# A change to a kernel

A Trainium2 kernel in raw Bass. Each change is traced through the code before it is run; then its result is given, and at the end why.

## The inputs

From the reference program:

~~~python
kernel_name = 'mk_conv_seq_d4_conv_nchw384_r2_b30434'
~~~

The reference program's inputs, by name, type and shape:

~~~text
x: float32 [2, 192, 112, 112]
L0_conv_qkv_w: float32 [192, 576]
L0_conv_proj_w: float32 [192, 192]
L0_conv_proj_b: float32 [192]
L0_conv_ln1_g: float32 [192]
L0_conv_ln1_b: float32 [192]
L0_conv_ln2_g: float32 [192]
L0_conv_ln2_b: float32 [192]
L0_conv_fc1_w: float32 [192, 768]
L0_conv_fc1_b: float32 [768]
L0_conv_fc2_w: float32 [768, 192]
L0_conv_fc2_b: float32 [192]
L1_conv_fusion_w: float32 [192, 384]
L1_conv_fusion_b: float32 [192]
L1_conv_ln_w: float32 [192]
L1_conv_ln_b: float32 [192]
L2_conv_dw_w: float32 [192, 1, 7, 7]
L2_conv_dw_b: float32 [192]
L2_conv_ln_w: float32 [192]
L2_conv_ln_b: float32 [192]
L2_conv_w1: float32 [192, 768]
L2_conv_b1: float32 [768]
L2_conv_grn_gamma: float32 [768]
L2_conv_grn_beta: float32 [768]
L2_conv_w2: float32 [768, 192]
L2_conv_b2: float32 [192]
L3_conv_w_lk: float32 [192, 1, 13, 13]
L3_conv_w_b0: float32 [192, 1, 5, 5]
L3_conv_w_b1: float32 [192, 1, 7, 7]
L3_conv_w_b2: float32 [192, 1, 7, 7]
L3_conv_w_b3: float32 [192, 1, 3, 3]
L3_conv_w_b4: float32 [192, 1, 3, 3]
L3_conv_w_b5: float32 [192, 1, 3, 3]
L3_conv_bn_gamma: float32 [7, 192]
L3_conv_bn_beta: float32 [7, 192]
L3_conv_bn_mean: float32 [7, 192]
L3_conv_bn_var: float32 [7, 192]
~~~

## The kernel

This version passes the check below. Parts that the changes do not touch are left out, as marked.

~~~python
import concourse.bass as bass
from concourse import mybir
from contextlib import ExitStack
F32 = mybir.dt.float32
F32R = mybir.dt.float32r
ALU = mybir.AluOpType
ACT = mybir.ActivationFunctionType
AX = mybir.AxisListType
C = 192
KC = 2
CH = C // KC
HID = 4 * C
MC = HID // 128
IMG, BY, BX = 2, 14, 7
HW = 112
PER = BY * BX
NB = IMG * PER
NP = NB // 2
NS = IMG * BY
# ... lines 20 to 22 left out
GP = 40
GROWS = 32
GSZ = GROWS * GP
# ... lines 26 to 28 left out
RLO = [11 - (side // 2 + 3) for side in SIDES]
RUN = [(rows - 1) * GP + 32 for rows in NROWS]
class Step:
    def __init__(self, g, j, unroll):
        self.g, self.j, self.unroll = g, j, unroll
# ... lines 34 to 37 left out
    def back(self, lag):
        return Step(self.g, self.j - lag, self.unroll)
# ... lines 40 to 47 left out
    def reached(self, k):
        return not self.fixed or self.n >= k
    def inside(self, count):
        return not self.fixed or 0 <= self.n < count
    def buf(self, ring):
        return self.j % ring
    def pair(self):
        return Step(self.g, self.j // 2, self.unroll // 2)
    def turn(self, ring):
        return self.g * (self.unroll // ring) + self.j // ring
def run_steps(eng, count, unroll, head, lag, body):
    assert (count - head) % unroll == 0
    for j in range(head):
        body(Step(0, j, unroll))
    with eng.Fori(0, (count - head) // unroll) as g:
        for j in range(unroll):
            body(Step(g, head + j, unroll))
    for j in range(count, count + lag):
        body(Step(0, j, unroll))
def at_hand(eng, value):
    return value if isinstance(value, int) else eng.snap(eng.to_reg(value))
def view(ap, dims, shift=0):
    return bass.AP(ap.tensor, ap.offset + shift, [list(ap.ap[0])] + [list(d) for d in dims])
# ... lines 71 to 74 left out
class Scope:
    def __init__(self, nc, tag, stack):
        self.nc, self.tag, self.stack = nc, tag, stack
    def sb(self, name, shape, dtype=F32):
        return self.stack.enter_context(self.nc.sbuf_tensor(f"{self.tag}_{name}", shape, dtype))
    def parts(self, name, shape):
        return self.sb(name + "_hi", shape, F32R), self.sb(name + "_lo", shape, F32R)
    def sem(self, name):
        return self.nc.alloc_semaphore(f"{self.tag}_{name}")
    def sems(self, name, n):
        return [self.sem(f"{name}{i}") for i in range(n)]
def prepare(nc, a, d, stack):
# ... lines 87 to 98 left out
    zrow = s.sb("zrow", [CH, KC, HW])
    padded = [[s.sb(f"pad{i}{h}", [CH, KC, GSZ]) for h in range(2)] for i in range(2)]
    loaded, var_ok, inv_ok, zeroed, built, biased, stored, chain, cleared = (
        s.sem(x) for x in ("loaded", "var_ok", "inv_ok", "zeroed", "built", "biased", "stored", "chain", "cleared"))
    nload = len(taps) + 1 + 4
    with nc.Block() as block:
        @block.sync
        def _(sp):
            for t, name in zip(wt, taps):
                sp.dma_start(t[:, :, :, :], a["L3_conv_" + name].rearrange("(k p) o y x -> p k (o y) x", k=KC)).then_inc(loaded, 16)
            sp.dma_start(w7[:, :, :, :], a["L2_conv_dw_w"].rearrange("(k p) o y x -> p k (o y) x", k=KC)).then_inc(loaded, 16)
            for i, name in enumerate(("gamma", "beta", "mean", "var")):
                sp.dma_start(bn[:, i, :, :], a["L3_conv_bn_" + name].rearrange("(k p) j -> p k j", k=KC)).then_inc(loaded, 16)
# ... lines 112 to 126 stand in the diff
            nc.gpsimd.memset(half[:, :, :], -0.5).then_inc(cleared, 1)
            for i in range(2):
                for h in range(2):
                    nc.gpsimd.memset(padded[i][h][:, :, :], 0.0).then_inc(cleared, 1)
            pool.wait_ge(loaded, 16 * nload)
            nc.gpsimd.tensor_scalar(bn[:, 3], bn[:, 3], 1e-5, None, ALU.add).then_inc(var_ok, 1)
            pool.wait_ge(var_ok, 1)
            pool.wait_ge(cleared, 1)
            nc.gpsimd.tensor_tensor(inv[:, :, :], bn[:, 3], half[:, :, :], ALU.pow).then_inc(inv_ok, 1)
        @block.vector
        def _(dve):
            done = [0]
            def then(ins):
                done[0] += 1
                ins.then_inc(chain, 1)
                dve.wait_ge(chain, done[0])
            dve.wait_ge(loaded, 16 * nload)
            dve.wait_ge(inv_ok, 1)
            dve.wait_ge(cleared, 5)
            then(nc.vector.tensor_tensor(inv[:, :, :], inv[:, :, :], bn[:, 0], ALU.mult))
            then(nc.vector.tensor_tensor(shift[:, :, :], inv[:, :, :], bn[:, 2], ALU.mult))
            then(nc.vector.tensor_tensor(shift[:, :, :], bn[:, 1], shift[:, :, :], ALU.subtract))
            nc.vector.reduce_sum(bias[:, :], shift[:, :, :], AX.X).then_inc(biased, 1)
            for k in range(KC):
                then(nc.vector.tensor_scalar(merged[:, k], wt[0][:, k], inv[:, k, 0:1], None, ALU.mult))
# ... lines 152 to 155 left out
            for i, (src, n_taps) in enumerate(((w7, 7), (merged, KW))):
                off = (KW - n_taps) // 2
                for h in range(2):
                    for k in range(KC):
# ... lines 160 to 164 left out
                        if h:
                            n = 6 - off
                            first = view(src[:, k, 0, 0:1], [[-n_taps, n_taps], [-1, n]], (n_taps - 1) * n_taps + n - 1)
# ... lines 168 to 174 left out
XGROUP = 48
EXPANSIONS = 2 * 2 * 8 * (C // XGROUP)
def expand(eng, d, n, done):
# ... lines 178 to 180 left out
    src = bass.AP(taps.tensor, taps.offset + (RLO[i] + 7 - r) * GP + 7 + group * XGROUP * GSZ, [[GSZ, XGROUP], [-1, 8], [1, RUN[i]]])
    first = 64 * h + 8 * r
    eng.dma_start(d["wide"][i][group * XGROUP:(group + 1) * XGROUP, first:first + 8, :], src).then_inc(done, 16)
def attention(nc, a, d, X, PS, expanded, stack):
    s = Scope(nc, "att", stack)
    XR = 12
# ... lines 187 to 198 left out
    ve = s.sb("ve", [128, 2])
    rs = s.sb("rs", [128, 2])
    mhalf = s.sb("mhalf", [128, 2])
# ... lines 202 to 224 left out
    wloaded, ready, loaded = s.sem("wloaded"), s.sem("ready"), s.sems("loaded", 4)
# ... lines 226 to 231 left out
    READY = 4 + 4 * 2
    HEAD, LAG, U = 16, 9, 12
    with nc.Block() as block:
        @block.sync
        def _(sp):
# ... lines 237 to 246 left out
            def body(t):
                freed = at_hand(sp, t.n - XR + 1)
                if t.reached(4):
                    sp.wait_ge(q["stats"], t.n - 3)
                if t.reached(XR):
                    sp.wait_ge(q["resid"], freed)
                sp.dma_start(x[:, t.buf(XR), :], d["x"][bass.ds(t.n, 1)].rearrange("o p c -> (o p) c")).then_inc(loaded[t.buf(4)], 16)
# ... lines 254 to 258 left out
        def _(pool):
# ... lines 260 to 270 left out
            def body(t):
# ... lines 272 to 278 left out
                nc.gpsimd.tensor_scalar(ve[:, :], mv[:, both, 1], 1e-5, None, ALU.add).then_inc(q["var_ok"], 1)
# ... lines 280 to 282 left out
                nc.gpsimd.tensor_tensor(rs[:, :], ve[:, :], mhalf[:, :], ALU.pow).then_inc(q["rstd"], 1)
                reached, freed = at_hand(pool, u.n + 1), at_hand(pool, u.n)
# ... lines 285 to 293 left out
        def _(dve):
            done = [0]
# ... lines 296 to 360 left out
        def _(act):
            act.wait_ge(q["weights"], 1)
            act.wait_ge(ready, READY)
            def body(t):
# ... lines 365 to 390 left out
                if b.inside(NB):
# ... lines 392 to 394 left out
                    for w in range(2):
                        for e in range(2):
                            src = psV[64 * w:64 * w + 64, :].rearrange("p (e h c) -> p e h c", e=2, h=4)[:, e]
# ... lines 398 to 513 left out
class NormUp:
# ... lines 515 to 517 left out
        self.nc, self.X, self.eps, self.ring = nc, X, eps, ring
# ... lines 519 to 524 left out
        self.ve = s.sb("ve", [128, ring])
        self.rs = s.sb("rs", [128, ring])
# ... lines 527 to 533 left out
        self.q = {x: s.sem(x) for x in ("ready", "loaded", "w1_ready", "shift", "scaled", "high", "stats", "aggr", "var_ok", "rstd",
                                        "xn_ready", "xt", "h_high", "h_ready", "up", "gelu")}
    def load(self, eng, raw, w, b, g, shift):
        eng.dma_start(self.b1[:, :], b.rearrange("(m p) -> p m", m=MC)).then_inc(self.q["loaded"], 16)
        for at_, rows, slot in self.PACKED:
            eng.dma_start(raw[at_, slot, :], w[rows, :]).then_inc(self.q["loaded"], 16)
            for i, vector in enumerate((g, shift)):
                eng.dma_start(self.gb[at_, i, slot:slot + 1], vector[rows].rearrange("(p o) -> p o", o=1)).then_inc(self.q["loaded"], 16)
# ... lines 542 to 563 left out
            nc.vector.tensor_scalar(raw[:, k, :], raw[:, k, :], self.gb[:, 0, k:k + 1], None, ALU.mult).then_inc(q["scaled"], 1)
# ... lines 565 to 575 left out
        reached = at_hand(dve, b.n + 1)
# ... lines 577 to 579 left out
    def rstd(self, pool, b):
        nc, q = self.nc, self.q
        one = slice(b.buf(self.ring), b.buf(self.ring) + 1)
        pool.wait_ge(q["aggr"], b.n + 1)
        nc.gpsimd.tensor_tensor(self.ve[:, one], self.mv[:, b.buf(self.ring), 1:2], self.small[:, 0:1], ALU.add).then_inc(q["var_ok"], 1)
        pool.wait_ge(q["var_ok"], b.n + 1)
        if b.reached(self.ring):
            pool.wait_ge(q["xn_ready"], b.n - self.ring + 1)
        nc.gpsimd.tensor_tensor(self.rs[:, one], self.ve[:, one], self.small[:, 1:2], ALU.pow).then_inc(q["rstd"], 1)
    def normalize(self, dve, pair):
# ... lines 590 to 592 left out
        for b in pair.blocks():
            dve.wait_ge(q["rstd"], b.n + 1)
            one = b.buf(self.ring)
            nc.vector.tensor_scalar(self.xn[:, b.buf(2), :], at(self.X, b.n), self.mv[:, one, 0:1], self.rs[:, one:one + 1],
                                    ALU.subtract, ALU.mult).then_inc(q["xn_ready"], 1)
    def transpose(self, pe, pair, swapped=False):
# ... lines 599 to 609 left out
    def high(self, act, pair):
# ... lines 611 to 615 left out
        nc.scalar.activation(self.hb[0:64, pair.buf(2), :], self.psT[0:64, 256:512], ACT.Identity).then_inc(q["h_high"], 1)
    def low(self, dve, pair):
# ... lines 618 to 620 left out
        nc.vector.tensor_tensor(self.hb[64:128, pair.buf(2), :], self.psT[0:64, 256:512], as_f32(self.hb[0:64, pair.buf(2), :]),
                                ALU.subtract).then_inc(q["h_ready"], 1)
    def up(self, pe, pair):
# ... lines 624 to 627 left out
        for i in range(self.BANKS):
            if pair.reached(1):
                pe.wait_ge(q["gelu"], (pair.n - 1) * self.BANKS + i + 1)
            for e in range(2):
                m = slice((2 * i + e) * 128, (2 * i + e + 1) * 128)
# ... lines 633 to 635 left out
    def gelu(self, act, pair, hid):
        nc, q = self.nc, self.q
        for i in range(self.BANKS):
            act.wait_ge(q["up"], pair.n * self.BANKS + i + 1)
            for e in range(2):
                m = 2 * i + e
                last = nc.scalar.activation(hid[:, m, :], self.psU[i][:, e * 256:(e + 1) * 256], ACT.Gelu, bias=self.b1[:, m:m + 1])
            last.then_inc(q["gelu"], 1)
def mlp(nc, a, d, X, PS, stack):
    s = Scope(nc, "mlp", stack)
    n = NormUp(nc, s, X, PS, 1e-5, BX)
    w2 = s.sb("w2", [128, MC, C])
    b2 = s.sb("b2", [128, C])
    x1 = s.sb("x1", [128, 2, C])
    WIDE = HW + 2
# ... lines 651 to 663 stand in the diff
        def _(sp):
            n.load(sp, w1raw, a["L0_conv_fc1_w"], a["L0_conv_fc1_b"], a["L0_conv_ln2_g"], a["L0_conv_ln2_b"])
            sp.dma_start(w2[:, :, :], a["L0_conv_fc2_w"].rearrange("(m p) n -> p m n", m=MC)).then_inc(q["w2loaded"], 16)
            sp.dma_start(b2[:, :], a["L0_conv_fc2_b"].partition_broadcast(128)).then_inc(q["w2loaded"], 16)
            for img in range(IMG):
                with sp.Fori(0, BY // 2) as g:
# ... lines 670 to 678 stand in the diff
            n.constants(pool)
            pool.wait_ge(q["w2loaded"], 32)
            def body(t):
                p = t.back(5)
                if p.inside(NP):
                    for b in p.blocks():
                        reached = at_hand(pool, b.n + 1)
                        pool.wait_ge(q["w2loaded"], 32)
                        pool.wait_ge(q["x1_ready"], reached)
                        nc.gpsimd.tensor_copy(at(X, b.n), x1[:, b.buf(2), :]).then_inc(q["kept"], 1)
                p = t.back(1)
                if p.inside(NP):
                    for b in p.blocks():
                        pool.wait_ge(n.q["xn_ready"], b.n + 1)
                        nc.gpsimd.tensor_tensor(at(X, b.n), at(X, b.n), b2[:, :], ALU.add).then_inc(q["biased"], 1)
                if t.inside(NP):
                    for b in t.blocks():
                        n.rstd(pool, b)
            run_steps(pool, NP, U, HEAD, LAG, body)
        @block.vector
# ... lines 699 to 719 stand in the diff
                    n.normalize(dve, p)
                if t.inside(NP):
                    for b in t.blocks():
                        n.stats(dve, b)
# ... lines 724 to 729 stand in the diff
                        dve.wait_ge(q["x1t"], p.n)
                        dve.wait_ge(q["kept"], p.n * 2)
                    for b in p.blocks():
                        dve.wait_ge(q["down"], b.n + 1)
# ... lines 734 to 740 stand in the diff
            act.wait_ge(n.q["w1_ready"], 2)
            act.wait_ge(q["sides"], 1)
            def body(t):
                p = t.back(2)
                if p.inside(NP):
                    n.high(act, p)
                p = t.back(5)
                if p.inside(NP):
# ... lines 749 to 755 stand in the diff
                            last = nc.scalar.activation(dst, src, ACT.Identity)
                        last.then_inc(q["strip_ready"], 1)
                p = t.back(3)
                if p.inside(NP):
                    if p.reached(2):
                        act.wait_ge(q["down"], p.n * 2 - 2)
                    n.gelu(act, p, hid[:, p.buf(2)])
            run_steps(act, NP, U, HEAD, LAG, body)
        @block.tensor
        def _(pe):
            n.shift_bias(pe, w1raw)
            pe.wait_ge(q["w2loaded"], 32)
            def down(p, i):
                b = p.blocks()[i]
                pe.wait_ge(n.q["gelu"], p.n * n.BANKS + n.BANKS)
                if b.reached(2):
                    pe.wait_ge(q["x1_ready"], b.n - 1)
                for m in range(MC):
                    last = nc.tensor.matmul(psD[i], hid[:, p.buf(2), m, i * 128:(i + 1) * 128], w2[:, m, :], start=(m == 0), stop=(m == MC - 1))
                last.then_inc(q["down"], 1)
            def body(t):
                p = t.back(2)
                if p.inside(NP):
                    n.transpose(pe, p)
                p = t.back(4)
                if p.inside(NP):
                    down(p, 0)
                p = t.back(5)
                if p.inside(NP):
                    pe.wait_ge(q["x1_ready"], p.n * 2 + 2)
                    if p.reached(1):
                        pe.wait_ge(q["strip_ready"], p.n * 2)
# ... lines 788 to 790 left out
                    last.then_inc(q["x1t"], 1)
                p = t.back(3)
                if p.inside(NP):
                    n.up(pe, p)
                p = t.back(4)
                if p.inside(NP):
                    down(p, 1)
            run_steps(pe, NP, U, HEAD, LAG, body)
def sobel(nc, a, d, X, PS, stack):
    s = Scope(nc, "sobel", stack)
# ... lines 801 to 821 stand in the diff
        return view(edge[0:CH, t.buf(2), e, 0, 0:1], [[8, 8], [64, 2 * BX], [1, 8]])
    def per_block(i):
        return view(row[:, i, 0:1], [[0, BX], [1, C]])
    def rows8(ap):
        return ap.rearrange("p r (b c) -> p r b c", c=8)
    with nc.Block() as block:
        @block.sync
        def _(sp):
            sp.dma_start(wf[0:CH, :, :], a["L1_conv_fusion_wT"].rearrange("(k p) n -> p k n", p=CH)).then_inc(q["wloaded"], 16)
# ... lines 831 to 855 stand in the diff
            sp.wait_ge(q["stored"], 16 * NS)
        @block.gpsimd
# ... lines 858 to 877 stand in the diff
            for e in range(2 * KC):
                rows = CH + 1 if e == 0 else CH
                nc.vector.reduce_sum(mean[0:rows, e:e + 1], wf[0:rows, e, :], AX.X).then_inc(q["wsum"], 1)
            dve.wait_ge(q["wsum"], 2 * KC)
            for e in range(2 * KC):
                rows = CH + 1 if e == 0 else CH
                nc.vector.tensor_scalar(mean[0:rows, e:e + 1], mean[0:rows, e:e + 1], 1.0 / C, None, ALU.mult).then_inc(q["wmean"], 1)
            dve.wait_ge(q["wmean"], 2 * KC)
            for e in range(2 * KC):
# ... lines 887 to 899 stand in the diff
                nc.vector.tensor_tensor(in_blocks(t, KC + k), rows8(v[:, 2:10, :]), rows8(v[:, 0:8, :]), ALU.subtract).then_inc(q["ey"], 1)
# ... lines 901 to 949 stand in the diff
                pe.wait_ge(q["ey"], t.n * KC + KC)
                if t.reached(2):
                    pe.wait_ge(q["normed"], t.n * BX - BX)
                for j in range(BX):
                    for e in range(2 * KC):
                        rows = CH + 1 if e == 0 else CH
                        last = nc.tensor.matmul(psF(t, j), edge[0:rows, t.buf(2), e, j, :], wf[0:rows, e, :], start=(e == 0), stop=(e == 2 * KC - 1))
                    last.then_inc(q["fused"], 1)
            run_steps(pe, NS, U, HEAD, 0, body)
def depthwise(nc, tag, turn, q, loaded, wide, bias, X, PS, out, expanded, stack):
    s = Scope(nc, tag, stack)
    U, HEAD, R, G = 8, 8, 4, 4
    raw = s.sb("raw", [128, U, RUN[turn]])
    mats = s.sb("mats", [128, R, 2, 24, 16])
    xc = s.sb("xc", [128, R, IMG, BY, BX])
    xs = s.sb("xs", [128, R, IMG * BY, BX])
    brow = s.sb("brow", [128, C])
    res = s.sb("res", [128, 2, G, NB]) if out is not None else None
    first = turn * C
    held = slice(RLO[turn], RLO[turn] + NROWS[turn])
    stored = s.sems("stored", 2) if out is not None else None
    def ps(b):
        return PS[:, b.buf(4), 0:NB].rearrange("p (i y x) -> p i y x", i=IMG, y=BY)
    def toeplitz(b, shifted):
        return view(raw[:, b.buf(U), 0:1], [[GP, NROWS[turn]], [1, 16]], 16 * (1 - shifted))
    with nc.Block() as block:
        @block.sync
        def _(sp):
            sp.dma_start(brow[:, :], bias.partition_broadcast(128)).then_inc(q["bloaded"], 16)
            sp.wait_ge(expanded, 16 * EXPANSIONS)
            def body(t):
                b = t.ahead(first)
                if t.reached(U):
                    sp.wait_ge(q["mats_a"], b.n - U + 1)
                    sp.wait_ge(q["mats_b"], b.n - U + 1)
                src = wide[bass.ds(t.n, 1)].rearrange("o p g -> (o p) g")
                sp.dma_start(raw[:, b.buf(U), :], src).then_inc(loaded[b.buf(U)], 16)
            run_steps(sp, C, U, HEAD, 0, body)
        @block.gpsimd
        def _(pool):
            nc.gpsimd.memset(mats[:, :, :, :, :], 0.0).then_inc(q["cleared"], 1)
            nc.gpsimd.memset(xs[:, :, :, :], 0.0).then_inc(q["ready"], 1)
            pool.wait_ge(q["ready"], turn + 1)
            def body(t):
                b = t.ahead(first)
                reached = at_hand(pool, b.n - R + 1)
                pool.wait_ge(q["ready"], turn + 1)
                if b.reached(R):
                    pool.wait_ge(q["conv"], reached)
                for h in range(2):
                    if h:
                        pool.wait_ge(q["xs_half"], b.n + 1)
                    src = X[64 * h:64 * h + 64, :, bass.ds(t.n, 1)].rearrange("p (y x) o -> p y (x o)", x=BX)
                    dst = xs[64 * h:64 * h + 64, b.buf(R), :, :]
                    last = nc.gpsimd.tensor_copy(dst[:, :, h:h + BX - 1], src[:, :, 1 - h:BX - h])
                    if not h:
                        last.then_inc(q["xs_half"], 1)
                last.then_inc(q["xs_ready"], 1)
            run_steps(pool, C, U, HEAD, 0, body)
        @block.vector
        def _(dve):
            dve.wait_ge(q["cleared"], turn + 1)
            def body(t):
                b = t.ahead(first)
                if b.reached(R):
                    dve.wait_ge(q["conv"], b.n - R + 1)
                nc.vector.tensor_copy(xc[:, b.buf(R)].rearrange("p i y x -> p (i y x)"), X[:, :, bass.ds(t.n, 1)].rearrange("p b o -> p (b o)"))\
                    .then_inc(q["xc_ready"], 1)
                dve.wait_ge(loaded[b.buf(U)], b.turn(U) * 16 + 16)
                nc.vector.tensor_copy(mats[:, b.buf(R), 0, held, :], toeplitz(b, 0)).then_inc(q["mats_a"], 1)
            run_steps(dve, C, U, HEAD, 0, body)
        @block.scalar
        def _(act):
            act.wait_ge(q["bloaded"], 16 * (turn + 1))
            act.wait_ge(q["cleared"], turn + 1)
            def body(t):
# ... lines 1026 to 1036 left out
                src = PS[:, b.buf(4), 0:NB]
# ... lines 1038 to 1052 left out
        def _(pe):
            def body(t):
                b = t.ahead(first)
                pe.wait_ge(q["xc_ready"], b.n + 1)
                pe.wait_ge(q["xs_ready"], b.n + 1)
                pe.wait_ge(q["mats_a"], b.n + 1)
                pe.wait_ge(q["mats_b"], b.n + 1)
                if b.reached(4):
                    pe.wait_ge(q["result"], b.n - 3)
                src = (xc[:, b.buf(R)], xs[:, b.buf(R)].rearrange("p (i y) x -> p i y x", i=IMG))
                for i, (oy, sh) in enumerate(((0, 0), (0, 1), (-1, 0), (-1, 1), (1, 0), (1, 1))):
                    ylo, yhi = max(0, -oy), BY - max(0, oy)
                    m = mats[:, b.buf(R), sh, 8 * (1 - oy):8 * (1 - oy) + 8, :].rearrange("p r c -> p (r c)")
                    last = nc.tensor.matmul(ps(b)[:, :, ylo:yhi, :], m, src[sh][:, :, ylo + oy:yhi + oy, :], start=(i == 0), stop=(i == 5))
                last.then_inc(q["conv"], 1)
            run_steps(pe, C, U, HEAD, 0, body)
def hidden(nc, a, d, X, PS, ss, stack):
    s = Scope(nc, "hid", stack)
    HR = 3
# ... lines 1072 to 1074 left out
    squares = s.sb("squares", [128, MC, 256])
    part = s.sb("part", [128, 2, MC])
    q = {x: s.sem(x) for x in ("sq_dve", "sq_act", "ss")}
    stored = s.sems("stored", HR)
    U, HEAD, LAG = 6, 8, 5
    BY_ACT = 2
    with nc.Block() as block:
# ... lines 1082 to 1084 left out
            def body(p):
                sp.wait_ge(n.q["gelu"], p.n * n.BANKS + n.BANKS)
                for i, b in enumerate(p.blocks()):
                    sp.dma_start(d["hid"][bass.ds(b.n, 1)].rearrange("o p m t -> (o p) m t"), hid[:, p.buf(HR), :, i * 128:(i + 1) * 128])\
                        .then_inc(stored[p.buf(HR)], 16)
# ... lines 1090 to 1095 left out
            def body(t):
                p = t.back(5)
                if p.inside(NP):
                    pool.wait_ge(q["sq_dve"], p.n * 4 + 4)
                    pool.wait_ge(q["sq_act"], p.n * BY_ACT + BY_ACT)
                    nc.gpsimd.tensor_copy(at(ss, p.n), part[:, p.buf(2), :]).then_inc(q["ss"], 1)
                if t.inside(NP):
                    for b in t.blocks():
                        n.rstd(pool, b)
            run_steps(pool, NP, U, HEAD, LAG, body)
        @block.vector
        def _(dve):
            n.weights(dve, w1raw)
            def body(t):
# ... lines 1110 to 1119 left out
                if p.inside(NP):
# ... lines 1121 to 1125 left out
                    for m in range(MC - BY_ACT):
                        y = hid[:, p.buf(HR), m, :]
                        nc.vector.scalar_tensor_tensor(squares[:, m, :], y, 1.0, y, ALU.mult, ALU.mult,
                                                       accum_out=part[:, p.buf(2), m:m + 1]).then_inc(q["sq_dve"], 1)
            run_steps(dve, NP, U, HEAD, LAG, body)
        @block.scalar
        def _(act):
            act.wait_ge(n.q["w1_ready"], 2)
            def body(t):
# ... lines 1135 to 1138 left out
                if p.inside(NP):
# ... lines 1140 to 1144 left out
                    for j in range(BY_ACT):
                        m = MC - BY_ACT + j
                        nc.scalar.activation(squares[:, m, :], hid[:, p.buf(HR), m, :], ACT.Square,
                                             accum_out=part[:, p.buf(2), m:m + 1]).then_inc(q["sq_act"], 1)
# ... lines 1149 to 1159 left out
            def body(t):
                p = t.back(2)
                if p.inside(NP):
                    n.transpose(pe, p, swapped=True)
                p = t.back(3)
                if p.inside(NP):
                    n.up(pe, p)
            run_steps(pe, NP, U, HEAD, LAG, body)
def response_norm(nc, a, PS, ss, gain2, cvec, stack):
# ... lines 1169 to 1178 left out
    scale = s.sb("scale", [128, IMG, MC])
# ... lines 1180 to 1182 left out
    with nc.Block() as block:
# ... lines 1184 to 1190 left out
        def _(pool):
# ... lines 1192 to 1195 left out
            nc.gpsimd.tensor_tensor(gx[:, :, :], tot[:, :, :], phalf[:, :, :], ALU.pow).then_inc(g["gx"], 1)
# ... lines 1197 to 1206 left out
        def _(dve):
            done = [0]
            def then(ins):
                done[0] += 1
                ins.then_inc(g["chain"], 1)
                dve.wait_ge(g["chain"], done[0])
            nc.vector.reduce_sum(tot[:, :, :], ss[:, :, :].rearrange("p (i n) m -> p i m n", i=IMG), AX.X).then_inc(g["tot"], 1)
            dve.wait_ge(g["loaded"], 64)
            nc.vector.tensor_copy(beta[:, :, :], view(gbv[:, 1, 0:1], [[1, MC], [0, 128]])).then_inc(g["beta"], 1)
# ... lines 1216 to 1226 left out
def project(nc, a, d, X, PS, gain2, cvec, stack):
    s = Scope(nc, "down", stack)
    R = BX
# ... lines 1230 to 1232 left out
    q = {x: s.sem(x) for x in ("resid", "down", "out")}
    with nc.Block() as block:
        @block.sync
        def _(sp):
            def body(b):
                if b.reached(R):
                    sp.wait_ge(q["down"], b.n - R + 1)
                sp.dma_start(hid[:, b.buf(R)], d["hid"][bass.ds(b.n, 1)].rearrange("o p m t -> (o p) m t")).then_inc(hloaded[b.buf(R)], 16)
                if b.reached(R):
                    sp.wait_ge(q["out"], b.n - R + 1)
                sp.dma_start(x2[:, b.buf(R), :], d["x2"][bass.ds(b.n, 1)].rearrange("o p c -> (o p) c")).then_inc(xloaded[b.buf(R)], 16)
            run_steps(sp, NB, R, R, 0, body)
        @block.gpsimd
        def _(pool):
            def body(b):
                pool.wait_ge(xloaded[b.buf(R)], b.turn(R) * 16 + 16)
                nc.gpsimd.tensor_tensor(x2[:, b.buf(R), :], x2[:, b.buf(R), :], cvec[:, :], ALU.add).then_inc(q["resid"], 1)
            run_steps(pool, NB, R, R, 0, body)
        @block.vector
        def _(dve):
            def body(b):
                dve.wait_ge(q["resid"], b.n + 1)
                dve.wait_ge(q["down"], b.n + 1)
                nc.vector.tensor_tensor(at(X, b.n), PS[:, b.buf(R), 0:C], x2[:, b.buf(R), :], ALU.add).then_inc(q["out"], 1)
            run_steps(dve, NB, R, R, 0, body)
        @block.tensor
        def _(pe):
            for img in range(IMG):
                def body(b):
                    b = Step(b.g, b.j + img * PER, R)
                    pe.wait_ge(hloaded[b.buf(R)], b.turn(R) * 16 + 16)
                    if b.reached(R):
                        pe.wait_ge(q["out"], b.n - R + 1)
                    for m in range(MC):
                        last = nc.tensor.matmul(PS[:, b.buf(R), 0:C], hid[:, b.buf(R), m, :], gain2[:, img, m, :], start=(m == 0), stop=(m == MC - 1))
                    last.then_inc(q["down"], 1)
# ... lines 1269 to 1275 stand in the diff
    d["taps"] = nc.dram_tensor("scratch_taps", [2, 2, C, GSZ], F32, kind="Internal").ap()
    d["wide"] = [nc.dram_tensor(f"scratch_wide{i}", [C, 128, RUN[i]], F32, kind="Internal").ap() for i in range(2)]
    d["bias"] = nc.dram_tensor("scratch_bias", [C], F32, kind="Internal").ap()
    with ExitStack() as stack:
        stack.enter_context(nc.allow_non_contiguous_dma(reason="vectors of 192 to 768 elements, once"))
        prepare(nc, a, d, stack)
    with ExitStack() as whole:
        whole.enter_context(nc.allow_non_contiguous_dma(reason="vectors of 192 to 768 elements, once"))
        X = whole.enter_context(nc.sbuf_tensor("X", [128, NB, C], F32))
        PS = whole.enter_context(nc.psum_tensor("PS", [128, 8, 512], F32))
        expanded = nc.alloc_semaphore("expanded")
        used = nc.snapshot_sems()
        with ExitStack() as stack:
            attention(nc, a, d, X, PS, expanded, stack)
        nc.clear_and_free_semaphores(nc.allocated_since(used))
        nc.all_engine_barrier()
        with ExitStack() as stack:
            mlp(nc, a, d, X, PS, stack)
        with ExitStack() as stack:
            sobel(nc, a, d, X, PS, stack)
        sems = Scope(nc, "dw", whole)
        convs = ({x: sems.sem(x) for x in ("bloaded", "ready", "cleared", "mats_a", "mats_b", "xc_ready", "xs_half", "xs_ready", "conv", "result")},
                 sems.sems("loaded", 8))
        with ExitStack() as stack:
            depthwise(nc, "dw7", 0, *convs, d["wide"][0], a["L2_conv_dw_b"], X, PS, None, expanded, stack)
        with ExitStack() as both:
            gain2 = both.enter_context(nc.sbuf_tensor("gain2", [128, IMG, MC, C], F32))
            cvec = both.enter_context(nc.sbuf_tensor("cvec", [128, C], F32))
            with nc.sbuf_tensor("ss", [128, NP, MC], F32) as ss:
# ... lines 1305 to 1334 left out
~~~

## The check

Each version is built for the chip and then run in the instruction-level simulator with its race detector on. The run must end, and the outputs must be finite and agree with the reference within bounds. A version can fail by a data race, a semaphore race, a deadlock, NaN or inf, wrong values, a read of memory that it has not written, or a refusal by the build. The simulator fills memory that was never written with NaN and refuses most reads of bytes that still belong to an earlier tile. The race detector takes semaphore waits and drains, with what follows from them, as order. Queue order serves between TensorE's matmuls and transposes, except in the row-tile case below; on another engine it does not order a compute instruction's write after an earlier compute instruction's read, whatever the distance. It also counts as data races, when nothing orders them, two engines on one PSUM bank and 32-partition quadrant, reads included; two matmuls from different row tiles of one tiling mode into one bank and quadrant; and two Pool instructions in which different Q7 cores both read or both write the same 16 partitions, the cores being counted from each operand's start partition. A wait on an engine's compute instruction covers its earlier compute instructions. Most reads of SBUF or PSUM bytes last written under another tensor's name are refused, padding included.

## Change 1, to the kernel above

~~~diff
--- before.py
+++ after.py
@@ -112,15 +112,14 @@
             sp.wait_ge(zeroed, 1)
             for img in range(IMG):
                 for r in (0, HW + 1):
-                    for x in ("u", "v"):
-                        sp.dma_start(d[x][img, :, r, :].rearrange("(k p) x -> p k x", k=KC), zrow[:, :, :]).then_inc(stored, 16)
+                    sp.dma_start(d["v"][img, :, r, :].rearrange("(k p) x -> p k x", k=KC), zrow[:, :, :]).then_inc(stored, 16)
             sp.wait_ge(built, 1)
             for i in range(2):
                 for h in range(2):
                     sp.dma_start(d["taps"][i, h].rearrange("(k p) g -> p k g", k=KC), padded[i][h][:, :, :]).then_inc(stored, 16)
             sp.wait_ge(biased, 1)
             sp.dma_start(d["bias"].rearrange("(k p) -> p k", k=KC), bias[:, :]).then_inc(stored, 16)
-            sp.wait_ge(stored, 16 * (4 * IMG + 4 + 1))
+            sp.wait_ge(stored, 16 * (2 * IMG + 4 + 1))
         @block.gpsimd
         def _(pool):
             nc.gpsimd.memset(zrow[:, :, :], 0.0).then_inc(zeroed, 1)
@@ -651,13 +650,14 @@
     strips = s.sb("strips", [128, 2 * KC * 8 * WIDE])
     strip = strips[0:CH, :].rearrange("p (t k r x) -> p t k r x", t=2, k=KC, r=8)
     sides = strips[0:CH, :].rearrange("p (r x) -> p r x", x=WIDE)[:, :, 0:WIDE:WIDE - 1]
-    u = s.sb("u", [CH, 8, HW])
-    v = s.sb("v", [CH, 8, HW])
+    u = s.sb("u", [CH, 9, HW])
+    carry = s.sb("carry", [CH, KC, HW])
+    live = s.sb("live", [CH, NS])
     w1raw = strips[:, 0:2 * HID].rearrange("p (k n) -> p k n", k=2)
     hid = s.sb("hid", [128, 2, MC, 256])
     psT1 = PS[0:CH, 5, :]
     psD = [PS[:, 6 + i, 0:C] for i in range(2)]
-    q = {x: s.sem(x) for x in ("w2loaded", "biased", "down", "x1_ready", "kept", "x1t", "strip_ready", "sides", "smooth", "uv", "stored")}
+    q = {x: s.sem(x) for x in ("w2loaded", "biased", "down", "x1_ready", "kept", "x1t", "strip_ready", "cleared", "sides", "differ", "carried", "summed", "smooth", "smoothed", "stored")}
     U, HEAD, LAG = 14, 14, 7
     with nc.Block() as block:
         @block.sync
@@ -670,9 +670,10 @@
                     for j in range(2):
                         for k in range(KC):
                             done = (g * 2 + (j + img * BY)) * KC + k
-                            sp.wait_ge(q["uv"], done + 1)
-                            for x, tile in (("u", u), ("v", v)):
-                                sp.dma_start(d[x][img, k * CH:(k + 1) * CH, bass.ds(g * 16 + (8 * j + 1), 8), :], tile[:, :, :]).then_inc(q["stored"], 16)
+                            sp.wait_ge(q["summed"], done + 1)
+                            sp.dma_start(d["u"][img, k * CH:(k + 1) * CH, bass.ds(g * 16 + 8 * j, 9), :], u[:, :, :]).then_inc(q["stored"], 16)
+                            sp.wait_ge(q["smoothed"], done + 1)
+                            sp.dma_start(d["v"][img, k * CH:(k + 1) * CH, bass.ds(g * 16 + (8 * j + 1), 8), :], strip[:, j, k, :, 1:HW + 1]).then_inc(q["stored"], 16)
             sp.wait_ge(q["stored"], 32 * NS * KC)
         @block.gpsimd
         def _(pool):
@@ -699,21 +700,42 @@
         def _(dve):
             n.weights(dve, w1raw)
             dve.wait_ge(n.q["w1_ready"], 2)
+            nc.vector.memset(carry[:, :, :], 0.0).then_inc(q["cleared"], 1)
+            nc.vector.memset(live[:, :], 1.0).then_inc(q["cleared"], 1)
+            dve.wait_ge(q["cleared"], 2)
+            nc.vector.memset(live[:, BY - 1:NS:BY], 0.0).then_inc(q["cleared"], 1)
             nc.vector.memset(sides, 0.0).then_inc(q["sides"], 1)
+            dve.wait_ge(q["cleared"], 3)
             dve.wait_ge(q["sides"], 1)
+            def piece_of(p, k):
+                strip_of = Step(p.g, p.j // BX * 2 + p.j % BX // 6, p.unroll // BX * 2)
+                return strip_of, strip_of.n * KC + k, strip[:, strip_of.buf(2), k, :, :]
             def across(p, k):
                 if not p.inside(NP) or p.j % BX not in (3, 6):
                     return
-                strip_of = Step(p.g, p.j // BX * 2 + p.j % BX // 6, p.unroll // BX * 2)
-                piece = strip_of.n * KC + k
-                src = strip[:, strip_of.buf(2), k, :, :]
+                strip_of, piece, src = piece_of(p, k)
                 dve.wait_ge(q["strip_ready"], strip_of.n * BX + BX)
                 if strip_of.reached(1) or k:
                     dve.wait_ge(q["stored"], piece * 32)
-                nc.vector.tensor_tensor(u[:, :, :], src[:, :, 2:WIDE], src[:, :, 0:HW], ALU.subtract)
-                nc.vector.scalar_tensor_tensor(v[:, :, :], src[:, :, 1:HW + 1], 2.0, src[:, :, 0:HW], ALU.mult, ALU.add).then_inc(q["smooth"], 1)
+                nc.vector.tensor_tensor(u[:, 1:9, :], src[:, :, 2:WIDE], src[:, :, 0:HW], ALU.subtract).then_inc(q["differ"], 1)
+                if strip_of.reached(1):
+                    dve.wait_ge(q["carried"], piece - 1)
+                nc.vector.tensor_copy(u[:, 0, :], carry[:, k, :]).then_inc(q["differ"], 1)
+                dve.wait_ge(q["differ"], piece * 2 + 2)
+                nc.vector.tensor_tensor(carry[:, k, :], u[:, 8, :], view(live[:, bass.ds(strip_of.n, 1)], [[0, HW]]), ALU.mult).then_inc(q["carried"], 1)
+                nc.vector.tensor_tensor(u[:, 0:8, :], u[:, 0:8, :], u[:, 1:9, :], ALU.add).then_inc(q["summed"], 1)
+            def along(p, k):
+                if not p.inside(NP) or p.j % BX not in (3, 6):
+                    return
+                strip_of, piece, src = piece_of(p, k)
+                upper = view(src[:, 0, 0:1], [[WIDE, 8], [-1, HW + 1]], HW + 1)
+                lower = view(src[:, 0, 0:1], [[WIDE, 8], [-1, HW + 1]], HW)
+                nc.vector.tensor_tensor(upper, upper, lower, ALU.add).then_inc(q["smooth"], 1)
                 dve.wait_ge(q["smooth"], piece + 1)
-                nc.vector.tensor_tensor(v[:, :, :], v[:, :, :], src[:, :, 2:WIDE], ALU.add).then_inc(q["uv"], 1)
+                nc.vector.tensor_tensor(src[:, :, 1:HW + 1], src[:, :, 1:HW + 1], src[:, :, 2:WIDE], ALU.add).then_inc(q["smoothed"], 1)
+                dve.wait_ge(q["smoothed"], piece + 1)
+                nc.vector.memset(src[:, :, HW + 1:WIDE], 0.0).then_inc(q["sides"], 1)
+                dve.wait_ge(q["sides"], piece + 2)
             def body(t):
                 p = t.back(1)
                 if p.inside(NP):
@@ -724,6 +746,8 @@
                 p = t.back(2)
                 if p.inside(NP):
                     n.low(dve, p)
+                for k in range(KC):
+                    along(t.back(6 + k), k)
                 p = t.back(4)
                 if p.inside(NP):
                     if p.reached(1):
@@ -734,7 +758,7 @@
                         dve.wait_ge(q["biased"], b.n + 1)
                         nc.vector.tensor_tensor(x1[:, b.buf(2), :], psD[b.buf(2)], at(X, b.n), ALU.add).then_inc(q["x1_ready"], 1)
                 for k in range(KC):
-                    across(t.back(6 + k), k)
+                    across(t.back(5 + k), k)
             run_steps(dve, NP, U, HEAD, LAG, body)
         @block.scalar
         def _(act):
@@ -749,7 +773,7 @@
                     act.wait_ge(q["x1t"], p.n + 1)
                     for i, b in enumerate(p.blocks()):
                         if b.reached(2 * BX) and b.buf(BX) == 0:
-                            act.wait_ge(q["uv"], b.turn(BX) * KC - KC)
+                            act.wait_ge(q["stored"], b.turn(BX) * (KC * 32) - KC * 32)
                         for k in range(KC):
                             dst = strip[:, b.buf(2 * BX) // BX, k, :, b.buf(BX) * 16 + 1:b.buf(BX) * 16 + 17].rearrange("p r (w c) -> p w r c", w=2)
                             src = psT1[:, (2 * i + k) * 128:(2 * i + k + 1) * 128].rearrange("p (w r c) -> p w r c", w=2, r=8)
@@ -801,21 +825,18 @@
     wf = s.sb("wf", [CH + 1, 2 * KC, C])
     mean = s.sb("mean", [CH + 1, 2 * KC])
     row = s.sb("row", [128, 2, C])
-    xu = s.sb("xu", [CH, KC, 10, HW])
+    xu = s.sb("xu", [CH, KC, 9, HW])
     xv = s.sb("xv", [CH, KC, 10, HW])
     edge = s.sb("edge", [CH + 1, 2, 2 * KC, BX, 128])
-    f = s.sb("f", [128, BX, C])
-    sq = s.sb("sq", [128, 2, C])
+    f = s.sb("f", [128, 2, BX, C])
+    sq = s.sb("sq", [128, 2, C], mybir.dt.bfloat16)
     ss = s.sb("ss", [128, 2, BX])
-    ve = s.sb("ve", [128, BX])
     rs = s.sb("rs", [128, 2, BX])
-    mhalf = s.sb("mhalf", [128, BX])
     uloaded, vloaded = s.sems("uloaded", KC), s.sems("vloaded", KC)
-    q = {x: s.sem(x) for x in ("wloaded", "ready", "wsum", "wmean", "centred", "rows2", "ex", "ey", "fused", "squared", "var_ok",
+    q = {x: s.sem(x) for x in ("wloaded", "ready", "wsum", "wmean", "centred", "ex", "ey", "fused", "squared",
                                "rstd", "normed", "scaled", "affine", "gelu", "added", "stored")}
-    U, HEAD = 2, 4
-    SLAG = 4
-    READY = 2
+    U, HEAD, LAG = 2, 6, 4
+    SLAG = 5
     def psF(t, j):
         return PS[:, 4 * t.buf(2) + j // 2, j % 2 * 256:j % 2 * 256 + C]
     def in_blocks(t, e):
@@ -831,25 +852,25 @@
             sp.dma_start(wf[CH:CH + 1, 0, :], a["L1_conv_fusion_b"].partition_broadcast(1)).then_inc(q["wloaded"], 16)
             for i, name in enumerate(("ln_w", "ln_b")):
                 sp.dma_start(row[:, i, :], a["L1_conv_" + name].partition_broadcast(128)).then_inc(q["wloaded"], 16)
-            def load(t, img, r):
+            def load(t, img, first):
                 for k in range(KC):
                     if t.reached(1):
                         sp.wait_ge(q["ex"], t.n * KC + k - KC + 1)
-                    sp.dma_start(xu[:, k, :, :], d["u"][img, k * CH:(k + 1) * CH, r, :]).then_inc(uloaded[k], 16)
+                    sp.dma_start(xu[:, k, :, :], d["u"][img, k * CH:(k + 1) * CH, bass.ds(first, 9), :]).then_inc(uloaded[k], 16)
                     if t.reached(1):
                         sp.wait_ge(q["ey"], t.n * KC + k - KC + 1)
-                    sp.dma_start(xv[:, k, :, :], d["v"][img, k * CH:(k + 1) * CH, r, :]).then_inc(vloaded[k], 16)
+                    sp.dma_start(xv[:, k, :, :], d["v"][img, k * CH:(k + 1) * CH, bass.ds(first, 10), :]).then_inc(vloaded[k], 16)
             def store(t):
                 sp.wait_ge(q["added"], t.n + 1)
                 sp.dma_start(d["x2"][bass.ds(t.n * BX, BX)].rearrange("b p c -> p b c"), X[:, bass.ds(t.n * BX, BX), :]).then_inc(q["stored"], 16)
             for img in range(IMG):
                 for j in range(SLAG):
                     t = Step(0, img * BY + j, 1)
-                    load(t, img, slice(8 * j, 8 * j + 10))
+                    load(t, img, 8 * j)
                     if t.reached(SLAG):
                         store(t.back(SLAG))
                 with sp.Fori(SLAG, BY) as g:
-                    load(Step(g, img * BY, 1), img, bass.ds(g * 8, 10))
+                    load(Step(g, img * BY, 1), img, g * 8)
                     store(Step(g, img * BY - SLAG, 1))
             for j in range(NS - SLAG, NS):
                 store(Step(0, j, 1))
@@ -858,20 +879,16 @@
         def _(pool):
             nc.gpsimd.memset(edge[CH:CH + 1, :, 0, :, :], 1.0).then_inc(q["ready"], 1)
             pool.wait_ge(q["ready"], 1)
-            nc.gpsimd.memset(mhalf[:, :], -0.5).then_inc(q["ready"], 1)
-            pool.wait_ge(q["ready"], 2)
-            def body(t):
-                b = t.back(1)
+            def body(t):
+                b = t.back(2)
                 if b.inside(NS):
-                    reached = at_hand(pool, b.n * BX + BX)
-                    pool.wait_ge(q["ready"], READY)
+                    reached, freed = at_hand(pool, b.n * BX + BX), at_hand(pool, b.n * BX - BX)
+                    pool.wait_ge(q["ready"], 1)
                     pool.wait_ge(q["squared"], reached)
-                    nc.gpsimd.tensor_scalar(ve[:, :], ss[:, b.buf(2), :], 1.0 / C, 1e-5, ALU.mult, ALU.add).then_inc(q["var_ok"], 1)
-                    pool.wait_ge(q["var_ok"], b.n + 1)
                     if b.reached(2):
-                        pool.wait_ge(q["normed"], b.n * BX - BX)
-                    nc.gpsimd.tensor_tensor(rs[:, b.buf(2), :], ve[:, :], mhalf[:, :], ALU.pow).then_inc(q["rstd"], 1)
-            run_steps(pool, NS, U, HEAD, 1, body)
+                        pool.wait_ge(q["normed"], freed)
+                    nc.gpsimd.tensor_scalar(rs[:, b.buf(2), :], ss[:, b.buf(2), :], 1e-5, -0.5, ALU.add, ALU.pow).then_inc(q["rstd"], 1)
+            run_steps(pool, NS, U, HEAD, LAG, body)
         @block.vector
         def _(dve):
             dve.wait_ge(q["wloaded"], 64)
@@ -887,13 +904,10 @@
                 rows = CH + 1 if e == 0 else CH
                 nc.vector.tensor_scalar(wf[0:rows, e, :], wf[0:rows, e, :], mean[0:rows, e:e + 1], None, ALU.subtract).then_inc(q["centred"], 1)
             def edges(t, k):
-                b = t.n * KC + k
                 dve.wait_ge(uloaded[k], t.n * 16 + 16)
-                u = xu[:, k, :, :]
-                nc.vector.tensor_tensor(u[:, 0:9, :], u[:, 0:9, :], u[:, 1:10, :], ALU.add).then_inc(q["rows2"], 1)
-                dve.wait_ge(q["rows2"], b + 1)
                 if t.reached(2):
                     dve.wait_ge(q["fused"], t.n * BX - BX)
+                u = xu[:, k, :, :]
                 nc.vector.tensor_tensor(in_blocks(t, k), rows8(u[:, 0:8, :]), rows8(u[:, 1:9, :]), ALU.add).then_inc(q["ex"], 1)
                 dve.wait_ge(vloaded[k], t.n * 16 + 16)
                 v = xv[:, k, :, :]
@@ -901,49 +915,53 @@
             def body(t):
                 if t.inside(NS):
                     edges(t, 0)
-                b = t.back(2)
+                c = t.back(4)
+                if c.inside(NS):
+                    dve.wait_ge(q["gelu"], c.n + 1)
+                    strip = X[:, bass.ds(c.n * BX, BX), :]
+                    nc.vector.tensor_tensor(strip, strip, f[:, c.buf(2), :, :], ALU.add).then_inc(q["added"], 1)
+                b = t.back(3)
                 if b.inside(NS):
+                    fb = f[:, b.buf(2), :, :]
                     dve.wait_ge(q["normed"], b.n * BX + BX)
-                    nc.vector.tensor_tensor(f[:, :, :], f[:, :, :], per_block(0), ALU.mult).then_inc(q["scaled"], 1)
+                    nc.vector.tensor_tensor(fb, fb, per_block(0), ALU.mult).then_inc(q["scaled"], 1)
                     dve.wait_ge(q["scaled"], b.n + 1)
-                    nc.vector.tensor_tensor(f[:, :, :], f[:, :, :], per_block(1), ALU.add).then_inc(q["affine"], 1)
+                    nc.vector.tensor_tensor(fb, fb, per_block(1), ALU.add).then_inc(q["affine"], 1)
                 if t.inside(NS):
                     edges(t, 1)
-                if b.inside(NS):
-                    dve.wait_ge(q["gelu"], b.n + 1)
-                    strip = X[:, bass.ds(b.n * BX, BX), :]
-                    nc.vector.tensor_tensor(strip, strip, f[:, :, :], ALU.add).then_inc(q["added"], 1)
-            run_steps(dve, NS, U, HEAD, 2, body)
+            run_steps(dve, NS, U, HEAD, LAG, body)
         @block.scalar
         def _(act):
-            def squares(b, js):
+            def squares(c, js):
                 for j in js:
-                    act.wait_ge(q["fused"], b.n * BX + min(j // 2 * 2 + 2, BX))
-                    if b.reached(2) and j == 0:
-                        act.wait_ge(q["rstd"], b.n - 1)
-                    if b.reached(1) or j > 1:
-                        act.wait_ge(q["squared"], b.n * BX + j - 1)
-                    nc.scalar.activation(sq[:, j % 2, :], psF(b, j), ACT.Square, accum_out=ss[:, b.buf(2), j:j + 1]).then_inc(q["squared"], 1)
-            def body(t):
-                b, c = t.back(2), t.back(1)
+                    act.wait_ge(q["fused"], c.n * BX + min(j // 2 * 2 + 2, BX))
+                    if c.reached(2) and j == 0:
+                        act.wait_ge(q["rstd"], c.n - 1)
+                    if c.reached(1) or j > 1:
+                        act.wait_ge(q["squared"], c.n * BX + j - 1)
+                    nc.scalar.activation(sq[:, j % 2, :], psF(c, j), ACT.Square, scale=float(C) ** -0.5,
+                                         accum_out=ss[:, c.buf(2), j:j + 1]).then_inc(q["squared"], 1)
+            def body(t):
+                a, b, c = t.back(4), t.back(2), t.back(1)
+                if a.inside(NS):
+                    act.wait_ge(q["affine"], a.n + 1)
+                    fa = f[:, a.buf(2), :, :]
+                    nc.scalar.activation(fa, fa, ACT.Gelu).then_inc(q["gelu"], 1)
+                if c.inside(NS):
+                    squares(c, range(0, 2))
                 if b.inside(NS):
                     act.wait_ge(q["rstd"], b.n + 1)
-                    if b.reached(1):
-                        act.wait_ge(q["added"], b.n)
+                    if b.reached(2):
+                        act.wait_ge(q["added"], b.n - 1)
                     for j in range(BX):
-                        nc.scalar.activation(f[:, j, :], psF(b, j), ACT.Identity, scale=rs[:, b.buf(2), j:j + 1]).then_inc(q["normed"], 1)
+                        nc.scalar.activation(f[:, b.buf(2), j, :], psF(b, j), ACT.Identity, scale=rs[:, b.buf(2), j:j + 1]).then_inc(q["normed"], 1)
                 if c.inside(NS):
-                    squares(c, range(0, 3))
-                if b.inside(NS):
-                    act.wait_ge(q["affine"], b.n + 1)
-                    nc.scalar.activation(f[:, :, :], f[:, :, :], ACT.Gelu).then_inc(q["gelu"], 1)
-                if c.inside(NS):
-                    squares(c, range(3, BX))
-            run_steps(act, NS, U, HEAD, 2, body)
+                    squares(c, range(2, BX))
+            run_steps(act, NS, U, HEAD, LAG, body)
         @block.tensor
         def _(pe):
             pe.wait_ge(q["wloaded"], 64)
-            pe.wait_ge(q["ready"], READY)
+            pe.wait_ge(q["ready"], 1)
             pe.wait_ge(q["centred"], 2 * KC)
             def body(t):
                 pe.wait_ge(q["ex"], t.n * KC + KC)
@@ -1269,7 +1287,7 @@
                 run_steps(pe, PER, R, R, 0, body)
 def build(nc, a, out):
     d = {"x": a["x"]}
-    d["u"] = nc.dram_tensor("scratch_u", [IMG, C, HW + 2, HW], F32, kind="Internal").ap()
+    d["u"] = nc.dram_tensor("scratch_u", [IMG, C, HW + 1, HW], F32, kind="Internal").ap()
     d["v"] = nc.dram_tensor("scratch_v", [IMG, C, HW + 2, HW], F32, kind="Internal").ap()
     d["x2"] = nc.dram_tensor("scratch_x2", [NB, 128, C], F32, kind="Internal").ap()
     d["hid"] = nc.dram_tensor("scratch_hid", [NB, 128, MC, 128], F32, kind="Internal").ap()
~~~

### Trace

1. Hunks in the diff's order.
 - `prepare`: `u` border zeroing goes; the `stored` total becomes 2*IMG+4+1.
 - `mlp` buffers: `u` has 9 rows, `v` goes, `carry` and `live` come; semaphores `cleared`, `differ`, `carried`, `summed`, `smoothed` replace `uv`.
 - `mlp` sync: `u` is stored as 9 rows at 8*strip, `v` straight from `strip`.
 - `mlp` vector: `across` builds row-pair sums, new `along` smooths in place; lags are 5+k and 6+k.
 - `mlp` scalar: strip reuse waits on `stored` instead of `uv`.
 - `sobel` buffers: `xu` has 9 rows, `f` has two slots, `sq` is bf16, `ve` and `mhalf` go; HEAD 6, LAG 4, SLAG 5.
 - `sobel` sync, gpsimd, vector, scalar, tensor: new loads, one-instruction rstd, a later pipeline, and squares 0 and 1 moved ahead of the normalisation.
 - `build`: scratch `u` has HW+1 rows.

2. `prepare` counts. The v rows give 2 per image, so 4 DMAs; taps give 4 and bias 1. That is 9, and 2*2+4+1 = 9. Closed.

3. Are all 113 scratch rows of `u` written? Strip s stores rows 8s to 8s+8; the last, s=13, stores 104 to 112. Row 8s+8 is stored twice, first as the bare difference and then by strip s+1 with the carry. Are the two writes ordered? `dve.wait_ge(q["stored"], piece * 32)` precedes the next `summed`, and SP waits on `summed`. At that moment exactly 32*piece increments have been issued, so the wait is a full count. Ordered.

4. `across` by hand, strip 0, k=0: rows 1 to 8 get the differences (`differ` 1), row 0 the carry (`differ` 2), then the wait for 2. `carry` takes row 8 times `live`; the sum writes rows 0 to 7 and reads rows 1 to 8 in ascending order, each source row being ahead of its overwrite. For strip 5, k=1, piece is 11: `carried` >= 10 includes piece 9, the same k. Rewriting `u` waits for `stored`, which follows `summed` and so covers every earlier DVE read. `live` is zero at 13 and 27, so strip 14 starts with a zero carry. Its first writers are the memsets behind `cleared` 3. Closed.

5. `along`: `upper` runs columns 113 down to 1 and `lower` 112 down to 0. Column c becomes x[c]+x[c-1], and each column is read as `lower` before it is rewritten. The second add runs upward and gives x[c-1]+2x[c]+x[c+1]. Column 113 is zeroed after `smoothed`, with `sides` reaching piece+2. The v DMA reads columns 1 to 112 only, so that memset does not meet it. The `across` reads of the strip finished at the `differ` wait.

6. Does `along` come before the next `across`? For pair p: across(0) at t=p+5, along(0) at p+6 and before across(1) in the same trip, along(1) at p+7. The last pair, 97, needs t=104 = NP+6, within LAG 7. Strip reuse: block 14 waits for `stored` >= 2*64-64 = 64, all four DMAs of strip 0. The scalar engine reaches it at t=12 and along(1) of strip 0 is at t=10, so no cycle forms.

7. Sobel space in bytes per partition: X 150528, wf 3072, mean 16, row 1536, xu 8064, xv 8960, edge 28672, f 10752, sq 768, ss 56, rs 56. The sum is 212480. The Trainium skill's SBUF page gives about 208 KiB usable. It fits by about 350 bytes, before small padding (32 bytes if rounded to 32).

8. Sobel sync. Loads cover rows 8j to 8j+8 of `u`, at most 112, and `v` up to 113. At trip t the store of strip t-5 needs `added` = t-4, made by DVE at trip t-1. Stores run 0 to 8, 9 to 13, 14 to 22, 23 to 27. Closed.

9. Pool: `scale=float(C) ** -0.5` makes the accumulator the mean square, so (ss+1e-5)^-0.5 is right. `rs` reuse waits for `normed` 7n-7, the whole of strip n-2. Whether Pool takes `pow` as a second scalar op the Trainium skill does not say. The bf16 `sq` is never read; the accumulator output `ss` is fp32.

10. Deadlock in the new order? At trip t: ACT gelu(t-4) needs `affine` from DVE trip t-1; DVE `added`(t-4) needs that gelu; ACT normalise(t-2) needs `added` >= t-3, that is strip t-4, from DVE trip t. DVE reaches it after edges(t,0), which needs strip t-2 fused and so `normed` of t-4, from ACT trip t-2. No cycle. The two `f` slots are protected by the same waits.

11. PSUM: squares of strip c wait for both matmul groups of a bank; PE reuses the half only after `normed` of strip t-2. Closed.

12. ACT `sq` reuse. The line is `sq[:, j % 2, :]` with `act.wait_ge(q["squared"], c.n * BX + j - 1)`. Within a strip, j=2 waits for 7n+1, which includes j=0. Across strips: BX is 7, so j=6 of strip n-1 writes slot 0 and raises `squared` to 7n. Then j=0 of strip n also writes slot 0 and waits only for 7n-1, which stops at j=5. Is the missing one covered elsewhere?

13. Before the change, normalise(b=t-2) stood ahead of squares(c=t-1), and `act.wait_ge(q["rstd"], b.n + 1)` meant that Pool had seen `squared` >= 7(t-2)+7, all of strip t-2. That closed the gap. Now `squares(c, range(0, 2))` runs before that wait.

14. First occurrence, t=2. ACT ended trip 1 with squares(0, 2..6), the last being j=6 into slot 0, `squared` 7. At t=2, `a` is outside, and squares(1, 0) waits for `fused` >= 9 and `squared` >= 6. `c.reached(2)` is false, so there is no rstd wait. `fused` 9 needs `ex` and `ey` of strip 1 and no square. Thus two adjacent ACT instructions write sq[:, 0, :] with nothing between them.

15. Steady trip, t=10, c=9: waits are `affine` 7 (strip 6), `fused` 65, `rstd` >= 8 (strips to 7), `squared` >= 62. Strip 8's j=6 is count 63. `fused` 65 rests on `normed` 56, strip 7, issued on ACT before strip 8's j=2. The gelu between them waits on older work. None covers count 63.

16. Does ACT queue order serve? The check grants queue order to TensorE only, and the Trainium skill's strict FIFO for ScalarE is about issue. The only purpose of the `squared` wait is the rewriting of `sq`, which nothing reads, so write after write needs a semaphore here. The values would survive, since `sq` is scratch.

17. Weighing. The `mlp` rewrite, counts, space and pipeline order close. The unordered double write of `sq` slot 0 at each strip boundary from strip 1 on exists on every schedule. Pool `pow` and the thin space margin are lesser doubts. The forecast is a data race on `sq`.

Verdict before the run: it fails with a data race (chance of passing: 12 in 100).

### Result

The version was refused by the build.

~~~text
AssertionError: tensor_scalar on nc.gpsimd: op0=add and op1=pow must each be one of bypass, add, subtract, mult, max, min, is_equal, is_gt, is_ge, is_le, is_lt, the Pool engine's TENSOR_SCALAR op set (neuron-cc: NCC_IXCG966 "Instruction engine check failed (Pool)"; a bit-vector op pair is a Vector-engine-only form there, NCC_IBIR766). not_equal and the bit-vector ops run on nc.vector.tensor_scalar; divide, pow, mod and abs_max on neither engine's tensor_scalar
  line 878, in sobel: @block.gpsimd
  line 891, in _: run_steps(pool, NS, U, HEAD, LAG, body)
  line 61, in run_steps: body(Step(0, j, unroll))
  line 890, in body: nc.gpsimd.tensor_scalar(rs[:, b.buf(2), :], ss[:, b.buf(2), :], 1e-5, -0.5, ALU.add, ALU.pow).then_inc(q["rstd"], 1)
~~~

## Trying a fix

The message refuses `op1=pow` in the Pool `tensor_scalar` that writes `rs`; `op0=add` is in the listed set. The change fused the old add and `tensor_tensor` power into that line. Step 9 only left the point open. Since `pow` is on neither engine's `tensor_scalar`, one repair is an add, a wait for it, and a `tensor_tensor` power with a filled `mhalf`. Adding in place in `ss` spares `ve`: `squares` rewrites a slot only after `rstd` of strip n-2. The other printed Pool `tensor_scalar` calls only add. Steps 12 to 15 also leave slot 0 of `sq` unordered: j=0 waits for 7n-1, but j=6 raises 7n. Alternating by (n+j)%2 makes its previous writer count 7n-1, which the printed wait covers.

~~~diff
--- before.py
+++ after.py
@@ -833,6 +833,7 @@
     ss = s.sb("ss", [128, 2, BX])
     rs = s.sb("rs", [128, 2, BX])
+    mhalf = s.sb("mhalf", [128, BX])
     uloaded, vloaded = s.sems("uloaded", KC), s.sems("vloaded", KC)
-    q = {x: s.sem(x) for x in ("wloaded", "ready", "wsum", "wmean", "centred", "ex", "ey", "fused", "squared",
+    q = {x: s.sem(x) for x in ("wloaded", "ready", "wsum", "wmean", "centred", "ex", "ey", "fused", "squared", "var_ok",
                                "rstd", "normed", "scaled", "affine", "gelu", "added", "stored")}
     U, HEAD, LAG = 2, 6, 4
@@ -880,13 +881,17 @@
             nc.gpsimd.memset(edge[CH:CH + 1, :, 0, :, :], 1.0).then_inc(q["ready"], 1)
             pool.wait_ge(q["ready"], 1)
+            nc.gpsimd.memset(mhalf[:, :], -0.5).then_inc(q["ready"], 1)
+            pool.wait_ge(q["ready"], 2)
             def body(t):
                 b = t.back(2)
                 if b.inside(NS):
                     reached, freed = at_hand(pool, b.n * BX + BX), at_hand(pool, b.n * BX - BX)
-                    pool.wait_ge(q["ready"], 1)
+                    pool.wait_ge(q["ready"], 2)
                     pool.wait_ge(q["squared"], reached)
+                    nc.gpsimd.tensor_scalar(ss[:, b.buf(2), :], ss[:, b.buf(2), :], 1e-5, None, ALU.add).then_inc(q["var_ok"], 1)
+                    pool.wait_ge(q["var_ok"], b.n + 1)
                     if b.reached(2):
                         pool.wait_ge(q["normed"], freed)
-                    nc.gpsimd.tensor_scalar(rs[:, b.buf(2), :], ss[:, b.buf(2), :], 1e-5, -0.5, ALU.add, ALU.pow).then_inc(q["rstd"], 1)
+                    nc.gpsimd.tensor_tensor(rs[:, b.buf(2), :], ss[:, b.buf(2), :], mhalf[:, :], ALU.pow).then_inc(q["rstd"], 1)
             run_steps(pool, NS, U, HEAD, LAG, body)
         @block.vector
@@ -940,5 +945,5 @@
                     if c.reached(1) or j > 1:
                         act.wait_ge(q["squared"], c.n * BX + j - 1)
-                    nc.scalar.activation(sq[:, j % 2, :], psF(c, j), ACT.Square, scale=float(C) ** -0.5,
+                    nc.scalar.activation(sq[:, (c.buf(2) + j) % 2, :], psF(c, j), ACT.Square, scale=float(C) ** -0.5,
                                          accum_out=ss[:, c.buf(2), j:j + 1]).then_inc(q["squared"], 1)
             def body(t):
~~~

Both Pool operations now use forms that the original kernel builds with, `var_ok` orders the power after the add, and `ready` 2 covers `mhalf`. The latter takes 28 bytes, so the sum of step 7 becomes 212508, still below about 212,800 with padding. The `sq` slots now follow the printed count. What remains is what the refusal hid: the unbuilt vector and scalar parts of `sobel`, and the overlapping in-place additions of `mlp`. A pass is likelier than not. Chance of passing: 72 in 100.

The patched version passed the check.

The pass confirms that the power as a `tensor_tensor` with `mhalf` builds, and that the patched kernel meets the check; it was not run on a chip. The patch cures the refusal and gives up the one-instruction `rstd`. The `sq` hunk was not tested alone, so the run does not prove that it was needed. Waiting for 7n at j=0 would also order that write.

## Why change 1 failed

The rule comes from the message: both ops of a Pool `tensor_scalar` must be in its listed set, and the refusal comes while the program is traced, before any order is examined. Before the change the second op was `ALU.add`, and the power stood in a `tensor_tensor` with a filled exponent tile; that two-instruction form kept these lines legal.

The trace in hindsight. Step 9 asked about the right operation and left it open. Step 17 then ranked it as a lesser doubt and wrongly forecast a data race as the result, although a build refusal precedes any race. The printed code gave a strong hint: `inv`, attention's `rs`, `NormUp.rstd` and `gx` all use `ALU.pow` in a `tensor_tensor` with a tensor exponent, and the change deleted such a pair together with `mhalf`.

The missing order of steps 12 to 15 recounts correctly, but no run showed it as a race: the failing version was not built, and the patched version no longer has it. There `(c.buf(2) + j) % 2` makes consecutive squares alternate slots across strips too. Step 7's 212480 bytes recounts.

To carry over. When a change gives a Pool `tensor_scalar` a new op, as its first or its second, check that op against the listed op set before tracing any order: `pow` is outside it, and outside the Vector engine's `tensor_scalar` too, while a Pool `tensor_tensor` with a filled exponent tile is accepted.
